# A change to a kernel

A Trainium2 kernel in raw Bass for eight cores. Each change is traced through the code before it is run; then its result is given, and at the end why.

## The inputs

From the reference program:

~~~python
kernel_name = 'mk_decoder_preln_d1_seqx_r4_9e0da5'
~~~

The reference program's inputs, by name, type and shape, before any split over the cores:

~~~text
x: float32 [32, 128, 256]
ctx_1024: float32 [32, 128, 256]
L0_attn_time_decay: float32 [256]
L0_attn_time_first: float32 [256]
L0_attn_time_mix_k: float32 [1, 1, 256]
L0_attn_time_mix_v: float32 [1, 1, 256]
L0_attn_time_mix_r: float32 [1, 1, 256]
L0_attn_W_key: float32 [256, 256]
L0_attn_W_value: float32 [256, 256]
L0_attn_W_receptance: float32 [256, 256]
L0_attn_W_output: float32 [256, 256]
L0_xattn_Wi: float32 [256, 256]
L0_xattn_bi: float32 [256]
L0_xattn_Wg: float32 [256, 256]
L0_xattn_bg: float32 [256]
L0_xattn_A: float32 [256, 256]
L0_xattn_Bm: float32 [256, 256]
L0_xattn_Wo: float32 [256, 256]
L0_xattn_bo: float32 [256]
L0_xattn_decay: float32 [1, 16, 1]
L0_ffn_w_gate: float32 [1024, 256]
L0_ffn_w_up: float32 [1024, 256]
L0_ffn_w_down: float32 [256, 1024]
~~~

## The kernel

This version passes the check below. Parts that the changes do not touch are left out, as marked.

~~~python
from collections import namedtuple
from contextlib import ExitStack
import concourse.bass as bass
from concourse import mybir
F32 = mybir.dt.float32
F16 = mybir.dt.float16
BF16 = mybir.dt.bfloat16
ALU = mybir.AluOpType
ACT = mybir.ActivationFunctionType
AX = mybir.AxisListType
CORES = 8
BATCH, T, D = 32, 128, 256
B = BATCH // CORES
INNER = 1024
P = 128
H = D // P
# ... lines 17 to 31 left out
TOKMAX = SMAX * B
Chunk = namedtuple("Chunk", "c p steps n first end seg set")
def make_chunks():
    out, t, seen = [], 0, {}
    for c, s in enumerate(STEPS):
        k = seen.get(s, 0)
        seen[s] = k + 1
        out.append(Chunk(c, c % 2, s, s * B, t, t + s, s + 1, (s, k % 2)))
        t += s
    return out
CHUNKS = make_chunks()
FIRST, SECOND, LAST = CHUNKS[0], CHUNKS[1], CHUNKS[-1]
SETS = sorted({s.set for s in CHUNKS})
# ... lines 45 to 58 left out
RING_STEPS = sorted([fill_step(j) for j in range(RING_READY, GROUPS)] + [keep_step(j) for j in range(GROUPS)]
                    + [s.end for s in CHUNKS[:-1]])
def ring_done(g):
    return 1 + RING_READY + sum(at <= g for at in RING_STEPS)
COLS = ["decay_rate", "first", "mix_k", "mix_v", "mix_r", "bi", "bg", "retain"]
def wait(eng, sem, value):
    if value > 0:
        eng.wait_ge(sem, value)
def run(step, start, pre, post, late, once, end):
    for piece, *part in start:
        piece(*part)
    for g in range(T):
        if step is not None:
            step(CHUNKS[[s.end > g for s in CHUNKS].index(True)], g)
# ... lines 73 to 75 left out
        for s in CHUNKS[:-1]:
            for at, piece, *part in (late if s.c == NCH - 2 else post):
                if s.end + at == g:
                    piece(s, *part)
        for s in CHUNKS[1:]:
# ... lines 81 to 83 left out
    for piece, *part in end:
# ... lines 85 to 93 left out
def decoder_layer(nc, x_d, ctx_d, cols_d, wk_d, wv_d, wr_d, wo_d, wi_d, wg_d, a_d, bm_d, wx_d,
                  bo_d, gate_d, up_d, down_d, out_d):
    with ExitStack() as ctx:
        def sb(name, shape, dt=F32):
            return ctx.enter_context(nc.sbuf_tensor(name, shape, dt))
        def sem(name):
            return ctx.enter_context(nc.semaphore(name))
        def sems(*names):
            return [sem(n) for n in names]
# ... lines 103 to 107 left out
        ps_a = bank("ps_a")
        ps_x = bank("ps_x")
        ps_f = bank("ps_f")
        ps_gu = pair(bank, "ps_gu")
        ps_ring = bank("ps_ring")
        cols = sb("cols", [P, len(COLS), H])
        wk, wv, wr, wo, wi, wg, wx = (sb(n, [P, H, D]) for n in ("wk", "wv", "wr", "wo", "wi", "wg", "wx"))
        w_now, w_before = ([sb(f"{n}{i}", [P, H, D]) for i in range(3)] for n in ("w_now", "w_before"))
        unmix = sb("unmix", [P, 3, H])
# ... lines 117 to 130 left out
        def seg_tile(name, s):
            return sb(f"{name}_{s[0]}_{s[1]}", [P, H, B, s[0] + 1])
        def step_tile(name, s):
            return sb(f"{name}_{s[0]}_{s[1]}", [P, H, B, s[0]])
        dec_seg = {n: sb(f"dec_seg{n}", [P, H, B, n + 1]) for n in sorted(set(STEPS))}
        kseg, vseg, oseg, aseg, bseg, bvseg, pseg, qseg = (
            {s: seg_tile(n, s) for s in SETS}
            for n in ("kseg", "vseg", "oseg", "aseg", "bseg", "bvseg", "pseg", "qseg"))
        taur1 = step_tile("taur1", FIRST.set)
        dif = [{s: step_tile(f"dif{i}", s) for s in SETS} for i in range(3)]
        taur, ratio, fp, fq, den, rec, num, numg = (
            {s: step_tile(n, s) for s in SETS} for n in ("taur", "ratio", "fp", "fq", "den", "rec", "num", "numg"))
        cin = sb("cin", [P, H, B, T])
        ret_dec = {n: sb(f"ret_dec{n}", [P, H, B, n + 1]) for n in sorted(set(STEPS))}
        cseg, rseg = ({s: seg_tile(n, s) for s in SETS} for n in ("cseg", "rseg"))
        xin = sb("xin", [P, NCH, D])
        x2bo = sb("x2bo", [P, NCH, D])
        xn1, x2, xn2, x3, xc3, ot = (pair(sb, n, [P, D]) for n in ("xn1", "x2", "xn2", "x3", "xc3", "ot"))
# ... lines 149 to 154 stand in the diff
        xqm, xqT = pair(sb, "xqm", [P, D], F16), pair(sb, "xqT", [P, H, P], BF16)
        am3, amc, ramc, qs, sgh, hsc = (pair(sb, n, [P, 1]) for n in ("am3", "amc", "ramc", "qs", "sgh", "hsc"))
        th = pair(sb, "th", [P, UW])
        eg = pair(sb, "eg", [P, UW])
        idle = sb("idle", [P, 1])
        eg_last = sb("eg_last", [P, UNITS, UW])
        hid, hqm = sb("hid", [P, INNER]), sb("hqm", [P, INNER], F16)
        amh, amax, rmax, qh = (sb(n, [P, w]) for n, w in (("amh", UNITS), ("amax", 1), ("rmax", 1), ("qh", 1)))
        hmax, dq = pair(sb, "hmax", [P, 1]), pair(sb, "dq", [P, 1])
        hqT = sb("hqT", [P, NK, P], BF16)
        ld_x = [sem(f"ld_x{c}") for c in range(NCH)]
        ld_small, ld_ctx, ld_bo = sems("ld_small", "ld_ctx", "ld_bo")
        stored = [sem(f"stored{c}") for c in range(NCH)]
        ld_w = {n: sem(f"ld_{n}") for n in ("wk", "wv", "wr", "wo", "wi", "wg", "a", "bm", "wx")}
        ld_ffn = sems("ld_gate", "ld_up", "ld_down")
        zeroed, s_const, s_ident16, s_exp_w, s_cols, s_wdec, s_seg = sems(
            "zeroed", "s_const", "s_ident16", "s_exp_w", "s_cols", "s_wdec", "s_seg")
        s_warm, s_retdec = sem("s_warm"), sem("s_retdec")
        s_sgh, s_hsc, s_dq = sems("s_sgh", "s_hsc", "s_dq")
        s_ab, s_prep, s_ahi, s_alo = sems("s_ab", "s_prep", "s_ahi", "s_alo")
        s_wsum, s_wtot, s_wmean, s_wscale, s_wround, s_wclip, s_wq = sems(
            "s_wsum", "s_wtot", "s_wmean", "s_wscale", "s_wround", "s_wclip", "s_wq")
# ... lines 177 to 182 stand in the diff
        s_dif = sems("s_dif_decay", "s_dif_key", "s_dif_bonus")
        s_kvr = sems("s_k", "s_v", "s_r")
        s_o, s_exp, s_q, s_p, s_bv, carried_o = sems("s_o", "s_exp", "s_q", "s_p", "s_bv", "carried_o")
        carried_q, carried_p, carried_r = sems("carried_q", "carried_p", "carried_r")
        s_fq, s_den, s_rec, s_fp, s_num, s_numg, s_y = sems("s_fq", "s_den", "s_rec", "s_fp", "s_num", "s_numg", "s_y")
        pe_att, s_x2, s_x2bo, pe_xn2T = sems("pe_att", "s_x2", "s_x2bo", "pe_xn2T")
        s_csq, s_retr, s_ret, pe_inp, s_inp, pe_gate, s_tau, s_ginp = sems(
            "s_csq", "s_retr", "s_ret", "pe_inp", "s_inp", "pe_gate", "s_tau", "s_ginp")
        s_hi, s_lo, pe_rec, s_state = sems("s_hi", "s_lo", "pe_rec", "s_state")
        s_ring = sem("s_ring")
        s_taur1, s_silu = sems("s_taur1", "s_silu")
        pe_wx, s_x3, s_am3, s_amc, s_ramc, s_qs, s_xqm, pe_xqT, s_xqT = sems(
            "pe_wx", "s_x3", "s_am3", "s_amc", "s_ramc", "s_qs", "s_xqm", "pe_xqT", "s_xqT")
        pe_gu, s_th, s_eg, s_h, s_amh, s_amax, s_hmax, s_rmax, s_qh = sems(
            "pe_gu", "s_th", "s_eg", "s_h", "s_amh", "s_amax", "s_hmax", "s_rmax", "s_qh")
        pe_hqT, pe_dn, s_out = sems("pe_hqT", "pe_dn", "s_out")
        HALVES = 2
        s_hq, s_hqT = ([sem(f"{n}{q}") for q in range(HALVES)] for n in ("s_hq", "s_hqT"))
        REC_PARTS = [0, 1, 2, 5, 8]
        def hb(t):
            return t.rearrange("p h b t -> p (h b) t")
        def flat(t):
            return t[:].rearrange("p h b t -> p (h b t)")
        def by_tb(t):
            return t.rearrange("p h b t -> p h t b")
        def tokens(t, s):
            return t[:, :, 0:s.n].rearrange("p h (t b) -> p h t b", b=B)
# ... lines 210 to 216 stand in the diff
        def spare_bank(g):
            return ps_rec[1 - CHUNKS[[s.end > g for s in CHUNKS].index(True)].p]
        def hidden_bank(s, u):
            return (*ps_gu, ps_a, ps_x)[u] if s is LAST else ps_gu[u % 2]
        def as_hbt(ps, s):
            return ps[:, 0:H * s.n].rearrange("p (h t b) -> p h b t", h=H, t=s.steps)
        def recs(chunks):
            return (len(REC_PARTS) - 1) * (chunks - 1) + 1 if chunks else 0
        def difference(eng, s, m):
            wait(eng, s_o, s.c + 1)
            before, now = hb(oseg[s.set][:, :, :, 0:s.steps]), hb(oseg[s.set][:, :, :, 1:s.seg])
            k = hb(kseg[s.set][:, :, :, 1:s.seg])
            a, b = ((before, now), (k, now), (before, k))[m]
            eng.tensor_tensor(hb(dif[m][s.set][:]), a, b, ALU.subtract).then_inc(s_dif[m], 1)
        def numerator(eng, s):
# ... lines 232 to 237 stand in the diff
            eng.tensor_tensor(tokens(yT[s.p], s), by_tb(numg[s.set][:]), by_tb(rec[s.set][:]),
                               ALU.mult).then_inc(s_y, 1)
        def normalise(eng, s, k, src, dst):
            n = s.n
            wait(eng, s_rs[k], s.c + 1)
            eng.tensor_scalar(dst, src, mv[k][s.p][0:n, 0:1], rs[k][s.p][0:n, 0:1], ALU.subtract, ALU.mult)\
                .then_inc(s_xn[k], 1)
        def norm1(eng, s):
            normalise(eng, s, 0, xin[0:s.n, s.c, :], xn1[s.p][0:s.n])
        def norm2(eng, s):
            normalise(eng, s, 1, x2[s.p][0:s.n], xn2[s.p][0:s.n])
        def gated_inp(eng, s):
            wait(eng, s_tau, s.c + 1)
            w = slice(0, s.n)
            eng.tensor_tensor(ginp[s.p][:, :, w], tau[s.p][:, :, w], inp[s.p][:, :, w], ALU.mult).then_inc(s_ginp, 1)
        def centre3(eng, s):
            wait(eng, s_mv[2], s.c + 1)
            eng.tensor_scalar(xc3[s.p][0:s.n], x3[s.p][0:s.n], mv[2][s.p][0:s.n, 0:1], None, ALU.subtract)\
                .then_inc(s_xn[2], 1)
        block = ctx.enter_context(nc.Block())
        @block.sync
        def _(sp):
            def load_x(s):
                sp.dma_start(xin[0:s.n, s.c, :], x_d[s.first * B:s.end * B]).then_inc(ld_x[s.c], 16)
            def weight(name, t, src):
# ... lines 263 to 272 stand in the diff
            weight("bm", ab, bm_d)
            sp.dma_start(bo[:], bo_d).then_inc(ld_bo, 16)
            weight("wi", wi, wi_d)
            weight("wg", wg, wg_d)
            for m, src in enumerate((gate_d, up_d, down_d)):
                sp.dma_start(w_in[:, m, :], src).then_inc(ld_ffn[m], 16)
            weight("wx", wx, wx_d)
            for s in CHUNKS[2:]:
                load_x(s)
            for s in CHUNKS:
                sp.wait_ge(s_out, s.c + 1)
                sp.dma_start(out_d[s.first * B:s.end * B], ot[s.p][0:s.n, :]).then_inc(stored[s.c], 16)
            for s in CHUNKS:
                sp.wait_ge(stored[s.c], 16)
        @block.gpsimd
        def _(pool):
# ... lines 289 to 294 left out
            pool.memset(xnT[:, :, 0:B], 0.0)
            first = CHUNKS[0].set
            pool.memset(kseg[first][:, :, :, 0:1], NEG)
            pool.memset(bseg[first][:, :, :, 0:1], 0.0)
            pool.memset(bvseg[first][:, :, :, 0:1], 0.0)
# ... lines 300 to 308 left out
            pool.tensor_scalar(ident16[:], ident[:], 1.0, 0.0, ALU.mult, ALU.add).then_inc(s_ident16, 1)
            def on_pool(piece):
                return lambda s, *part: piece(pool, s, *part)
            def denominator(s):
                wait(pool, s_fq, s.c + 1)
                pool.tensor_scalar(hb(den[s.set][:]), hb(fq[s.set][:]), 2.0, 2.0, ALU.mult, ALU.add).then_inc(s_den, 1)
            def rstd(s, k):
                n = s.n
                wait(pool, s_mv[k], s.c + 1)
                pool.tensor_tensor(ve[k][s.p][0:n], mv[k][s.p][0:n, 1:2], eps[0:n], ALU.add).then_inc(s_ve[k], 1)
                wait(pool, s_ve[k], s.c + 1)
                pool.tensor_tensor(rs[k][s.p][0:n], ve[k][s.p][0:n], nhalf[0:n], ALU.pow).then_inc(s_rs[k], 1)
            def gate_scales(s):
# ... lines 322 to 325 left out
                pool.tensor_scalar(sgh[p][0:n], amc[p][0:n], w_127[0:n, 0:1], 2.0 if s is LAST else 1.0, ALU.mult,
                                   ALU.mult).then_inc(s_sgh, 1)
                wait(pool, s_sgh, s.c + 1)
                pool.tensor_scalar(hsc[p][0:n], amc[p][0:n], w_127[0:n, 1:2],
                                   1.0 if s is LAST else sgh[p][0:n, 0:1], ALU.mult, ALU.mult).then_inc(s_hsc, 1)
# ... lines 331 to 336 left out
            def mix_weights_r(now):
                if now:
                    pool.wait_ge(ld_small, 16)
                    pool.wait_ge(ld_w["wr"], 16)
                else:
                    pool.wait_ge(s_unmix, 1)
                dst, done = (w_now[2], s_w_now[2]) if now else (w_before[2], s_w_before[2])
                for h in range(H):
                    share = cols[:, 4, h:h + 1] if now else unmix[:, 2, h:h + 1]
                    last = pool.tensor_scalar(dst[:, h], wr[:, h], share, 0.0, ALU.mult, ALU.add)
                last.then_inc(done, 1)
            def carry(s, t_from, t_to, ready, done):
                if s.c + 1 == NCH:
                    return
                wait(pool, ready, s.c + 1)
                pool.tensor_copy(hb(t_to[CHUNKS[s.c + 1].set][:, :, :, 0:1]),
                                 hb(t_from[s.set][:, :, :, s.steps:s.seg])).then_inc(done, 1)
# ... lines 354 to 361 stand in the diff
                pool.tensor_tensor(hb(numg[s.set][:]), hb(taur1[:]), hb(num[s.set][:]), ALU.mult).then_inc(s_numg, 1)
            def residual_bias(s):
                if s.c == 0:
                    pool.wait_ge(ld_bo, 16)
                wait(pool, s_x2, s.c + 1)
                pool.tensor_tensor(x2bo[0:s.n, s.c], x2[s.p][0:s.n], bo[0:s.n], ALU.add).then_inc(s_x2bo, 1)
            def ternary(m, j):
                pool.wait_ge(s_wclip, WPIECES * m + j + 1)
                w = slice(j * WP, (j + 1) * WP)
# ... lines 371 to 377 stand in the diff
            ], pre=[
                (-49, rstd, 0), (-30, on_pool(difference), 0), (-29, on_pool(difference), 1),
                (-28, on_pool(difference), 2), (-25, weigh), (-25, denominator), (-21, on_pool(numerator)),
                (-18, on_pool(quotient)), (-13, rstd, 1), (-5, carry, pseg, bvseg, s_p, carried_p), (-4, residual_bias),
                (-3, carry, qseg, bseg, s_q, carried_q), (-3, carry, oseg, kseg, s_o, carried_o),
                (-3, carry, rseg, cseg, s_retr, carried_r),
                (-3, on_pool(gated_inp)),
            ], post=[(5, on_pool(centre3)), (6, rstd, 2), (9, gate_scales), (32, down_scale)],
                late=[(5, on_pool(centre3)), (6, rstd, 2), (9, gate_scales), (26, down_scale)],
                once=[(4, residual_bias, FIRST)]
                + weight_pieces(ternary, TERNARY_AT),
# ... lines 389 to 394 stand in the diff
            def step(s, g):
                k = g - s.first
                wait(act, pe_rec, g + 1)
                if g == 0 or g in RING_STEPS:
                    act.wait_ge(s_ring, ring_done(g))
                if g == T - 1:
                    state = states[s.p][:, :, k * B:(k + 1) * B]
                else:
                    state = triples(g + 1, 1)[:, :, :, 2].rearrange("p b h -> p h b")
                act.activation(state, halves(ps_rec[s.p], s)[:, :, k * B:(k + 1) * B], ACT.Tanh,
                               scale=1.0 / PRE_SCALE).then_inc(s_state, 1)
            def mix_weights_now(i):
                act.wait_ge(ld_w[("wk", "wv")[i]], 16)
                for h in range(H):
                    last = act.activation(w_now[i][:, h], (wk, wv)[i][:, h], ACT.Copy, scale=cols[:, 2 + i, h:h + 1])
                last.then_inc(s_w_now[i], 1)
            def denominator(s):
                wait(act, s_fq, s.c + 1)
                act.activation(den[s.set][:], fq[s.set][:], ACT.Copy, scale=2.0, bias=2.0).then_inc(s_den, 1)
            def square_ctx(s):
                if s.c == 0:
                    act.wait_ge(ld_ctx, 16)
                act.activation(hb(cseg[s.set][:, :, :, 1:s.seg]), hb(cin[:, :, :, s.first:s.end]), ACT.Square)\
# ... lines 418 to 423 stand in the diff
                wait(act, pe_kvr[0], s.c + 1)
                act.activation(kseg[s.set][:, :, :, 1:s.seg], as_hbt(kvr_bank(s, 0), s), ACT.Copy).then_inc(s_kvr[0], 1)
            def evac_v(s):
                wait(act, pe_kvr[1], s.c + 1)
                act.activation(vseg[s.set][:, :, :, 1:s.seg], as_hbt(kvr_bank(s, 1), s), ACT.Copy).then_inc(s_kvr[1], 1)
            def evac_r(s):
                wait(act, pe_kvr[2], s.c + 1)
                act.activation(taur[s.set][:], as_hbt(kvr_bank(s, 2), s), ACT.Tanh, scale=0.5).then_inc(s_kvr[2], 1)
            def one_more(s):
                wait(act, s_kvr[2], s.c + 1)
                act.activation(taur1[:], taur[s.set][:], ACT.Copy, bias=1.0).then_inc(s_taur1, 1)
            def exp_decay(s):
# ... lines 436 to 438 left out
                for h in range(H):
                    last = act.activation(aseg[s.set][:, h, :, 1:s.seg], dif[0][s.set][:, h], ACT.Exp,
                                          bias=wdec[:, h:h + 1])
                last.then_inc(s_exp, 1)
            def exp_key(s):
                wait(act, s_dif[1], s.c + 1)
                act.activation(hb(bseg[s.set][:, :, :, 1:s.seg]), hb(dif[1][s.set][:]), ACT.Exp).then_inc(s_exp, 1)
            def exp_bonus(s):
                wait(act, s_dif[2], s.c + 1)
                for h in range(H):
                    last = act.activation(ratio[s.set][:, h], dif[2][s.set][:, h], ACT.Exp, bias=nfirst[:, h:h + 1])
                last.then_inc(s_exp, 1)
            def evac_inp(s):
                wait(act, pe_inp, s.c + 1)
                for h in range(H):
                    last = act.activation(inp[s.p][:, h, 0:s.n], halves(ps_x, s)[:, h], ACT.Identity,
                                          bias=cols[:, 5, h:h + 1])
                last.then_inc(s_inp, 1)
            def evac_gate(s):
                wait(act, pe_gate, s.c + 1)
                for h in range(H):
                    last = act.activation(tau[s.p][:, h, 0:s.n], halves(ps_x, s)[:, h], ACT.Tanh,
# ... lines 461 to 477 left out
            def evac_xq(s):
                wait(act, pe_xqT, s.c + 1)
                act.activation(xqT[s.p][:, :, 0:s.n], halves(ps_f, s), ACT.Identity, bias=nmagic16[:, 0:1])\
# ... lines 481 to 498 left out
                wait(act, pe_hqT, HALVES * (s.c - 1) + q + 1)
                w = slice(q * INNER // HALVES, (q + 1) * INNER // HALVES)
                act.activation(hqm[0:s.n, w], hid[0:s.n, w], ACT.Identity, scale=qh[0:s.n, 0:1],
                               bias=magic16[0:s.n, 0:1]).then_inc(s_hq[q], 1)
            def evac_hq(s, q):
                k = NK // HALVES
                wait(act, pe_hqT, HALVES * s.c + q + 1)
                wait(act, pe_dn, s.c)
                act.activation(hqT[:, k * q:k * (q + 1), 0:s.n],
# ... lines 508 to 515 stand in the diff
            ], pre=[
                (-47, evac_norm), (-33, evac_k), (-20, square_ctx), (-29, exp_decay), (-28, exp_key), (-27, exp_bonus), (-26, evac_v),
                (-21, evac_r), (-7, evac_inp), (-4, evac_gate),
            ], post=[
                (9, quantise_x), (11, evac_xq), (14, silu_tanh, 0), (15, silu_tanh, 1), (19, silu_tanh, 2),
                (26, silu_tanh, 3),
                (32, quantise_h, 0), (33, quantise_h, 1), (34, evac_hq, 0), (39, evac_hq, 1),
            ], late=[
                (9, quantise_x), (11, evac_xq), (14, silu_tanh, 0), (15, silu_tanh, 1), (19, silu_tanh, 2),
                (20, silu_tanh, 3), (26, quantise_h, 0), (27, quantise_h, 1), (28, evac_hq, 0), (29, evac_hq, 1),
            ], once=weight_pieces(weight_sum, SUM_AT, SUM_SCALAR) + weight_pieces(round_weights, ROUND_AT), end=[
# ... lines 527 to 529 left out
        def _(dve):
# ... lines 531 to 540 left out
            def step(s, g):
# ... lines 542 to 545 left out
                dve.scalar_tensor_tensor(out=gs_hi[q][:, :, :, 2],
                                         in0=tau[s.p][:, :, k * B:(k + 1) * B].rearrange("p h b -> p b h"), scalar=1.0,
                                         in1=triples(g, 1)[:, :, :, 2], op0=ALU.add, op1=ALU.mult).then_inc(s_hi, 1)
# ... lines 549 to 553 left out
            def fill(j):
                g = GROUP * j
                s = CHUNKS[[s.end > g for s in CHUNKS].index(True)]
                k = (g - s.first) * B
# ... lines 558 to 560 left out
                dve.tensor_scalar(triples(g, GROUP)[:, :, :, 1].rearrange("p b h -> p h b"),
                                  tau[s.p][:, :, k:k + GROUP * B], 1.0, None, ALU.add).then_inc(s_ring, 1)
            def keep(first, last):
                s = CHUNKS[[s.end >= first for s in CHUNKS].index(True)]
                n = last - first + 1
                k = (first - 1 - s.first) * B
                dve.tensor_copy(states[s.p][:, :, k:k + n * B],
                                triples(first, n)[:, :, :, 2].rearrange("p b h -> p h b")).then_inc(s_ring, 1)
            def keep_group(j):
                g = GROUP * j
                keep(g + (g in [0] + [s.end for s in CHUNKS]), g + GROUP - 1)
            def constants():
# ... lines 573 to 575 left out
                dve.tensor_scalar(nfirst[:], cols[:, 1, :], -1.0, None, ALU.mult)
                dve.tensor_scalar(bgh[:], cols[:, 6, :], 0.5, None, ALU.mult)
                dve.tensor_scalar(wdec[:], wdec[:], -1.0, None, ALU.mult).then_inc(s_wdec, 1)
                dve.wait_ge(s_wdec, 1)
                for n in dec_seg:
                    for h in range(H):
                        dve.tensor_scalar(dec_seg[n][:, h, :, 1:], dec_seg[n][:, h, :, 1:], wdec[:, h:h + 1], None,
                                          ALU.add)
                    last = dve.memset(dec_seg[n][:, :, :, 0:1], NEG)
                last.then_inc(s_seg, 1)
            def retention_decay():
                dve.wait_ge(s_retdec, len(ret_dec))
                for n in ret_dec:
                    for h in range(H):
                        last = dve.tensor_scalar(ret_dec[n][:, h, :, 1:], ret_dec[n][:, h, :, 1:], cols[:, 7, h:h + 1],
                                                 None, ALU.add)
                last.then_inc(s_seg, 1)
            def retention(s):
# ... lines 594 to 597 left out
                dve.tensor_tensor_scan(flat(rseg[s.set]), flat(ret_dec[s.steps]), flat(cseg[s.set]), 0.0,
                                       ALU.mult, ALU.add).then_inc(s_retr, 1)
            def recurrence_weights(part):
                if part == 0:
                    dve.wait_ge(ld_w["a"], 16)
                    dve.wait_ge(ld_w["bm"], 16)
                    dve.scalar_tensor_tensor(out=ab[:], in0=a32[:], scalar=0.5, in1=ab[:], op0=ALU.mult, op1=ALU.add)\
# ... lines 605 to 616 left out
            def weight_sum(m, j):
                dve.wait_ge(ld_ffn[m], 16)
                dve.tensor_reduce(w_sum[:, m, j:j + 1], w_in[:, m, j * WP:(j + 1) * WP], AX.X, ALU.add,
                                  apply_absolute_value=True).then_inc(s_wsum_vector, 1)
            def weight_totals(m0, m1):
                dve.wait_ge(s_wsum, len([m for m, _ in SUM_START + SUM_SCALAR if m < m1]))
                dve.wait_ge(s_wsum_vector, len([m for m, _ in SUM_VECTOR if m < m1]))
                dve.tensor_reduce(w_tot[:, m0:m1], w_sum[:, m0:m1, :], AX.X, ALU.add).then_inc(s_wpart, 1)
            def weight_scales(m0, m1):
                k = 1 if m0 == 0 else 2
                dve.wait_ge(s_wtot, k)
                dve.tensor_scalar(w_mean[:, m0:m1], ps_gu[0][:, m0:m1], 1.0 / (INNER * D), Q_MIN, ALU.mult, ALU.max)\
# ... lines 629 to 638 left out
            def stats(s, k, src):
                n = s.n
                dve.bn_stats(st[k][s.p][0:n], src).then_inc(s_st[k], 1)
                wait(dve, s_st[k], s.c + 1)
                dve.bn_aggr(mv[k][s.p][0:n], st[k][s.p][0:n]).then_inc(s_mv[k], 1)
            def on_dve(piece):
                return lambda s: piece(dve, s)
            def stats1(s):
                wait(dve, ld_x[s.c], 16)
                stats(s, 0, xin[0:s.n, s.c, :])
# ... lines 649 to 654 stand in the diff
                for h in range(H):
                    last = dve.tensor_scalar(w_before[i][:, h], (wk, wv)[i][:, h], unmix[:, i, h:h + 1], None, ALU.mult)
                last.then_inc(s_w_before[i], 1)
            def scan_max(s):
                if s.c == 0:
                    dve.wait_ge(s_seg, 3)
                wait(dve, s_kvr[0], s.c + 1)
                wait(dve, carried_o, s.c)
                dve.tensor_tensor_scan(flat(oseg[s.set]), flat(dec_seg[s.steps]), flat(kseg[s.set]), 0.0,
                                       ALU.add, ALU.max).then_inc(s_o, 1)
            def scan_q(s):
                wait(dve, s_exp, 3 * s.c + 2)
                wait(dve, carried_q, s.c)
                dve.tensor_tensor_scan(flat(qseg[s.set]), flat(aseg[s.set]), flat(bseg[s.set]), 0.0,
                                       ALU.mult, ALU.add).then_inc(s_q, 1)
            def scan_p(s):
                wait(dve, s_bv, s.c + 1)
                wait(dve, carried_p, s.c)
                dve.tensor_tensor_scan(flat(pseg[s.set]), flat(aseg[s.set]), flat(bvseg[s.set]), 0.0,
                                       ALU.mult, ALU.add).then_inc(s_p, 1)
            def bonus_q(s):
                wait(dve, s_exp, 3 * s.c + 3)
                wait(dve, s_q, s.c + 1)
                dve.scalar_tensor_tensor(out=hb(fq[s.set][:]), in0=hb(ratio[s.set][:]), scalar=RATIO_MAX,
                                         in1=hb(qseg[s.set][:, :, :, 0:s.steps]), op0=ALU.min, op1=ALU.mult)\
                    .then_inc(s_fq, 1)
            def bonus_p(s):
                wait(dve, s_p, s.c + 1)
                dve.scalar_tensor_tensor(out=hb(fp[s.set][:]), in0=hb(ratio[s.set][:]), scalar=RATIO_MAX,
                                         in1=hb(pseg[s.set][:, :, :, 0:s.steps]), op0=ALU.min, op1=ALU.mult)\
                    .then_inc(s_fp, 1)
            def reciprocal(s, j):
                wait(dve, s_den, s.c + 1)
                a, b = REC_PARTS[j:j + 2] if s.c else (REC_PARTS[0], REC_PARTS[-1])
                w = slice(*(H * B * s.steps * i // REC_PARTS[-1] for i in (a, b)))
                dve.reciprocal(flat(rec[s.set])[:, w], flat(den[s.set])[:, w])\
                    .then_inc(s_rec, 1)
            def gate_y(s):
                wait(dve, s_kvr[2], s.c + 1)
                wait(dve, s_num, s.c + 1)
                dve.scalar_tensor_tensor(out=hb(numg[s.set][:]), in0=hb(taur[s.set][:]), scalar=1.0,
                                         in1=hb(num[s.set][:]), op0=ALU.add, op1=ALU.mult).then_inc(s_numg, 1)
            def residual1(s):
                wait(dve, pe_att, s.c + 1)
                wait(dve, s_x2bo, s.c - 1)
                dve.tensor_tensor(x2[s.p][0:s.n], xin[0:s.n, s.c, :], ps_x[0:s.n, 0:D], ALU.add).then_inc(s_x2, 1)
# ... lines 701 to 703 left out
            def retained(s):
                wait(dve, pe_xn2T, s.c + 1)
                wait(dve, s_retr, s.c + 1)
                dve.tensor_tensor(tokens(ret[s.p], s),
                                  ps_x[:, 0:H * s.n].rearrange("p (h t b) -> p h t b", h=H, b=B),
                                  by_tb(rseg[s.set][:, :, :, 1:s.seg]), ALU.mult).then_inc(s_ret, 1)
            def residual2(s):
                wait(dve, pe_wx, s.c + 1)
                wait(dve, s_x2bo, s.c + 1)
                dve.tensor_tensor(x3[s.p][0:s.n], ps_f[0:s.n, 0:D], x2bo[0:s.n, s.c], ALU.add).then_inc(s_x3, 1)
# ... lines 714 to 731 left out
            def quantise_x(s):
                wait(dve, s_qs, s.c + 1)
                dve.tensor_scalar(xqm[s.p][0:s.n], xc3[s.p][0:s.n], qs[s.p][0:s.n, 0:1], MAGIC16, ALU.mult, ALU.add)\
                    .then_inc(s_xqm, 1)
            def gate_silu(s, u):
                wait(dve, s_th, UNITS * s.c + u + 1)
                wait(dve, s_h, UNITS * s.c + u - 1)
                dve.scalar_tensor_tensor(out=eg[u % 2][0:s.n], in0=th[u % 2][0:s.n], scalar=1.0,
                                         in1=hidden_bank(s, u)[0:s.n, 0:UW], op0=ALU.add, op1=ALU.mult)\
# ... lines 741 to 771 left out
            def residual3(s):
# ... lines 773 to 776 left out
                dve.scalar_tensor_tensor(out=ot[s.p][0:s.n], in0=ps_x[0:s.n, 0:D], scalar=dq[s.p][0:s.n, 0:1],
                                         in1=x3[s.p][0:s.n], op0=ALU.mult, op1=ALU.add).then_inc(s_out, 1)
            def quantise_h1(s):
                q = HALVES - 1
                wait(dve, s_qh, s.c + 1)
                wait(dve, pe_hqT, HALVES * s.c)
                w = slice(q * INNER // HALVES, (q + 1) * INNER // HALVES)
                dve.tensor_scalar(hqm[0:s.n, w], hid[0:s.n, w], qh[0:s.n, 0:1], MAGIC16, ALU.mult, ALU.add)\
                    .then_inc(s_hq[q], 1)
            def evac_hq1(s):
                q, k = HALVES - 1, NK // HALVES
                wait(dve, pe_hqT, HALVES * (s.c + 1))
                wait(dve, pe_dn, s.c)
                dve.tensor_scalar(hqT[:, k * q:k * (q + 1), 0:s.n],
# ... lines 791 to 800 stand in the diff
                (fill, 0),
            ], pre=[
                (-50, stats1), (-48, on_dve(norm1)), (-31, scan_max), (-26, scan_q), (-25, bonus_q), (-23, scan_p),
                (-23, reciprocal, 0), (-22, bonus_p), (-22, reciprocal, 1), (-21, reciprocal, 2),
                (-20, reciprocal, 3), (-19, gate_y), (-17, retention),
                (-15, residual1), (-14, stats2), (-12, on_dve(norm2)), (-10, retained),
            ], post=[
                (2, residual2), (3, stats3), (7, absmax3), (8, scales3),
                (16, gate_silu, 0), (17, hidden, 0), (19, gate_silu, 1), (19, hidden_max, 0), (20, hidden, 1),
                (21, hidden_max, 1), (21, gate_silu, 2), (22, hidden, 2), (23, hidden_max, 2), (28, gate_silu, 3),
# ... lines 811 to 816 left out
            ], once=[
# ... lines 818 to 821 left out
                + [(s.end, keep, s.end, s.end) for s in CHUNKS[:-1]]
                + weight_pieces(weight_sum, SUM_AT_VECTOR, SUM_VECTOR) + weight_pieces(clip_weights, CLIP_AT), end=[
# ... lines 824 to 829 left out
        def _(pe):
            pe.wait_ge(s_warm, 1)
            def keep_warm(n, spare=ps_rec[1], add=False):
                for a in range(0, n, WARM_N):
                    w = min(WARM_N, n - a)
                    pe.matmul(spare[:, 0:w], warm[:, 0:P], warm[:, 0:w], start=not add, stop=True,
                              skip_group_check=add)
            pe.wait_ge(s_ident16, 1)
            def step(s, g):
# ... lines 839 to 841 left out
                def out(m):
                    return ps_rec[s.p][:, m * s.n + k * B:m * s.n + (k + 1) * B]
# ... lines 844 to 846 left out
                for m in range(H):
                    for k2 in range(H):
                        for w in (a_hi, a_lo):
                            pe.matmul(out(m), w[:, k2, m * P:(m + 1) * P], gs_hi[q][:, :, k2, 2], start=False,
                                      stop=False, skip_group_check=True)
                wait(pe, s_lo, g)
                for m in range(H):
                    for k2 in range(H):
                        last = pe.matmul(out(m), a_hi[:, k2, m * P:(m + 1) * P], gs_lo[q][:, :, k2, 2], start=False,
                                         stop=(k2 == H - 1), skip_group_check=True)
                last.then_inc(pe_rec, 1)
            def transposes(dst, src, s):
                for h in range(H):
                    last = pe.transpose(dst[:, h * s.n:(h + 1) * s.n], src[0:s.n, h * P:(h + 1) * P],
                                        ident[0:s.n, 0:s.n])
                return last
            def project(dst, w, src, s, m):
                for k in range(H):
                    last = pe.matmul(halves(dst, s)[:, m], w[:, k, m * P:(m + 1) * P], src[:, k, 0:s.n],
                                     start=(k == 0), stop=(k == H - 1))
                return last
            def project_tokens(dst, w, src, s, k):
# ... lines 869 to 879 stand in the diff
                w = (w_before if before else w_now)[i]
                a = s.first * B + (0 if before else B)
                for k in range(H):
                    last = pe.matmul(kvr_bank(s, i)[:, m * s.n:(m + 1) * s.n], w[:, k, m * P:(m + 1) * P],
                                     xnT[:, k, a:a + s.n], start=(not before and k == 0), stop=(before and k == H - 1))
                if m == H - 1 and before:
                    last.then_inc(pe_kvr[i], 1)
            def att_out(s, k):
                if k == 0:
                    if s.c == 0:
                        pe.wait_ge(ld_w["wo"], 16)
# ... lines 891 to 894 left out
                last = project_tokens(ps_x, wo, yT[s.p], s, k)
                if k == H - 1:
                    last.then_inc(pe_att, 1)
            def norm2_T(s):
                wait(pe, s_xn[1], s.c + 1)
                transposes(ps_x, xn2[s.p], s).then_inc(pe_xn2T, 1)
            def inp_mm(s, m):
                if m == 0:
                    if s.c == 0:
                        pe.wait_ge(ld_w["wi"], 16)
                    wait(pe, s_ret, s.c + 1)
                last = project(ps_x, wi, ret[s.p], s, m)
                if m == H - 1:
                    last.then_inc(pe_inp, 1)
            def gate_mm(s, m):
                if m == 0:
                    if s.c == 0:
                        pe.wait_ge(ld_w["wg"], 16)
                    wait(pe, s_inp, s.c + 1)
                last = project(ps_x, wg, inp[s.p], s, m)
                if m == H - 1:
                    last.then_inc(pe_gate, 1)
            def preactivation(s, gated, m):
                if m == 0:
# ... lines 919 to 922 left out
                    else:
                        wait(pe, s_state, CHUNKS[s.c - 1].first)
                w, src = ((ab, inp), (an, ginp))[gated]
                for k in range(H):
                    last = pe.matmul(halves(ps_rec[s.p], s)[:, m], w[:, k, m * P:(m + 1) * P], src[s.p][:, k, 0:s.n],
                                     start=(not gated and m == 0 and k == 0), stop=False, skip_group_check=True)
                if s is FIRST and gated and m == H - 1:
                    last.then_inc(pe_rec, 1)
            def state_out(s, k):
                if k == 0:
                    if s.c == 0:
                        pe.wait_ge(ld_w["wx"], 16)
                    if s is LAST:
                        pe.wait_ge(s_state, T)
                    pe.wait_ge(s_ring, ring_done(s.end))
                    wait(pe, s_xqT, s.c)
                last = project_tokens(ps_f, wx, states[s.p], s, k)
                if k == H - 1:
                    last.then_inc(pe_wx, 1)
            def weight_total(m0, m1):
                pe.wait_ge(s_wpart, 1 if m0 == 0 else 2)
                pe.matmul(ps_gu[0][:, m0:m1], ones[:], w_tot[:, m0:m1], start=True, stop=True).then_inc(s_wtot, 1)
            def xq_T(s):
                wait(pe, s_xqm, s.c + 1)
                for h in range(H):
                    last = pe.matmul(ps_f[:, h * s.n:(h + 1) * s.n], xqm[s.p][0:s.n, h * P:(h + 1) * P],
                                     ident16[0:s.n, 0:s.n], start=True, stop=True)
                last.then_inc(pe_xqT, 1)
            def gate_up(s, u):
# ... lines 952 to 958 left out
                elif s is not LAST:
# ... lines 960 to 966 left out
            def hidden_T(s, q):
                wait(pe, s_hq[q], s.c + 1)
                for k in range(NK // HALVES):
                    c = q * NK // HALVES + k
                    last = pe.matmul(ps_gu[q][:, k * s.n:(k + 1) * s.n], hqm[0:s.n, c * P:(c + 1) * P],
                                     ident16[0:s.n, 0:s.n], start=True, stop=True)
                last.then_inc(pe_hqT, 1)
            def down(s, q):
                if q == 0:
# ... lines 976 to 978 left out
                    if s is LAST:
                        wait(pe, s_h, UNITS * NCH)
                wait(pe, s_hqT[q], s.c + 1)
                for k in range(q * NK // HALVES, (q + 1) * NK // HALVES):
                    last = pe.matmul(ps_x[0:s.n, 0:D], hqT[:, k, 0:s.n], w_q[:, 2, k * D:(k + 1) * D],
# ... lines 984 to 1005 left out
            def all_kvr(s, i):
                return [(kvr, s, i, m, before) for m in range(H) for before in (False, True)]
# ... lines 1008 to 1010 left out
                       down: INNER // HALVES // P * D}
            placed = [(s.first + at, columns[piece]) for s in CHUNKS[1:] for at, piece, *_ in pre]
            placed += [(s.end + at, columns[piece]) for s in CHUNKS[:-1]
                       for at, piece, *_ in (late if s.c == NCH - 2 else post)]
            weight_sums = [(14, weight_total, 0, 2), (17, weight_total, 2, 3)]
            placed += [(at, columns[piece]) for at, piece, *_ in weight_sums]
            once = list(weight_sums)
            for g in range(T):
                missing = BUSY - sum(n for at, n in placed if at == g)
                if missing > 0:
# ... lines 1021 to 1027 stand in the diff
                (inp_mm, FIRST, 1), (keep_warm, WARM_N), (gate_mm, FIRST, 0), (gate_mm, FIRST, 1),
                (preactivation, FIRST, 0, 0), (preactivation, FIRST, 0, 1),
                (preactivation, FIRST, 1, 0), (preactivation, FIRST, 1, 1),
            ], pre=pre, post=post, late=late, once=once, end=[
                (state_out, LAST, 0), (state_out, LAST, 1), (keep_warm, 12 * WARM_N, ps_rec[0]), (xq_T, LAST),
                (keep_warm, 2 * WARM_N, ps_rec[0]), (gate_up, LAST, 0), (gate_up, LAST, 1), (gate_up, LAST, 2), (gate_up, LAST, 3),
                (keep_warm, 19 * WARM_N, ps_rec[0]), (hidden_T, LAST, 0), (hidden_T, LAST, 1), (keep_warm, 2 * WARM_N, ps_rec[0]),
                (down, LAST, 0), (down, LAST, 1)])
def kernel(**inputs):
    import numpy as np
# ... lines 1038 to 1045 left out
    cols = [get[a_ + "time_decay"], get[a_ + "time_first"], get[a_ + "time_mix_k"], get[a_ + "time_mix_v"],
            get[a_ + "time_mix_r"], get[x_ + "bi"], get[x_ + "bg"],
            np.repeat(get[x_ + "decay"].reshape(-1), D // get[x_ + "decay"].size)]
    shared = {
        "cols": np.stack([half_cols(c.reshape(-1)) for c in cols], axis=1),
        "wk": by_rows(get[a_ + "W_key"]), "wv": by_rows(get[a_ + "W_value"]),
# ... lines 1052 to 1060 left out
    for core in range(CORES):
        mine = slice(core * B, (core + 1) * B)
        feeds.append({
            "in_x": np.ascontiguousarray(get["x"][mine].transpose(1, 0, 2).reshape(T * B, D)),
            "in_ctx": np.ascontiguousarray(get["ctx_1024"][mine].reshape(B, T, H, P).transpose(3, 2, 0, 1)),
            **shared})
    nc = bacc.Bacc("TRN2", target_bir_lowering=False, num_devices=CORES)
    names = ["x", "ctx", "cols", "wk", "wv", "wr", "wo", "wi", "wg", "a", "bm", "wx", "bo", "gate", "up", "down"]
    args = [nc.dram_tensor(f"in_{n}", feeds[0][f"in_{n}"].shape, F32, kind="ExternalInput").ap() for n in names]
    out = nc.dram_tensor("out", (T * B, D), F32, kind="ExternalOutput").ap()
    decoder_layer(nc, *args, out)
    r = run_bass_kernel_spmd(nc, feeds, core_ids=list(range(CORES)))
    y = [r.results[c]["out"].reshape(T, B, D).transpose(1, 0, 2) for c in range(CORES)]
    return np.concatenate(y, axis=0)
~~~

## The check

Each version is built for the chip and then run in the instruction-level simulator with its race detector on. The run must end, and the outputs must be finite and agree with the reference within bounds. A version can fail by a data race, a semaphore race, a deadlock, NaN or inf, wrong values, a read of memory that it has not written, or a refusal by the build. The simulator fills memory that was never written with NaN and refuses most reads of bytes that still belong to an earlier tile.

## Change 1, to the kernel above

~~~diff
--- before.py
+++ after.py
@@ -149,6 +149,7 @@
         st, mv, ve, rs = ([pair(sb, f"{n}{k}", [P, w]) for k in range(3)]
                           for n, w in (("st", 6), ("mv", 2), ("ve", 1), ("rs", 1)))
         xnT = sb("xnT", [P, H, B + T * B])
+        xk_now, xkT = (sb(n, [P, H, FIRST.n]) for n in ("xk_now", "xkT"))
         yT, ret, inp, tau, ginp = (pair(sb, n, [P, H, TOKMAX]) for n in ("yT", "ret", "inp", "tau", "ginp"))
         states = pair(sb, "states", [P, H, TOKMAX])
         gs_hi, gs_lo = pair(sb, "gs_hi", [P, B, H, 3], F16), pair(sb, "gs_lo", [P, B, H, 3], F16)
@@ -177,6 +178,7 @@
         s_wpart, s_wsum_vector = sems("s_wpart", "s_wsum_vector")
         s_st, s_mv, s_ve, s_rs, s_xn = ([sem(f"{n}{k}") for k in range(3)]
                                         for n in ("s_st", "s_mv", "s_ve", "s_rs", "s_xn"))
+        s_xk_now, s_xkT, s_xnT_half = sems("s_xk_now", "s_xkT", "s_xnT_half")
         pe_xnT, s_xnT, s_unmix = sems("pe_xnT", "s_xnT", "s_unmix")
         s_w_now, s_w_before = ([sem(f"{n}_{i}") for i in "kvr"] for n in ("s_w_now", "s_w_before"))
         pe_kvr = sems("pe_k", "pe_v", "pe_r")
@@ -210,7 +212,7 @@
         def halves(ps, s):
             return ps[:, 0:H * s.n].rearrange("p (h n) -> p h n", h=H)
         def kvr_bank(s, i):
-            return (ps_a, ps_f, ps_gu[0])[i] if s.c == 0 else ps_a
+            return (ps_x, ps_f, ps_gu[0])[i] if s.c == 0 else ps_a
         def triples(first, n):
             a = first % RING * B * H * 3
             return ps_ring[:, a:a + n * B * H * 3].rearrange("p (b h i) -> p b h i", h=H, i=3)
@@ -232,6 +234,9 @@
             wait(eng, s_fp, s.c + 1)
             eng.tensor_tensor(hb(num[s.set][:]), hb(fp[s.set][:]), hb(vseg[s.set][:, :, :, 1:s.seg]),
                                ALU.add).then_inc(s_num, 1)
+        def weighted(eng, s):
+            eng.tensor_tensor(hb(bvseg[s.set][:, :, :, 1:s.seg]), hb(bseg[s.set][:, :, :, 1:s.seg]),
+                              hb(vseg[s.set][:, :, :, 1:s.seg]), ALU.mult).then_inc(s_bv, 1)
         def quotient(eng, s):
             wait(eng, s_numg, s.c + 1)
             wait(eng, s_rec, recs(s.c + 1))
@@ -263,10 +268,9 @@
                 sp.dma_start(t[:], src).then_inc(ld_w[name], 16)
             load_x(CHUNKS[0])
             sp.dma_start(cols[:], cols_d).then_inc(ld_small, 16)
-            weight("wk", wk, wk_d)
             weight("wv", wv, wv_d)
+            load_x(CHUNKS[1])
             weight("wr", wr, wr_d)
-            load_x(CHUNKS[1])
             sp.dma_start(cin[:], ctx_d).then_inc(ld_ctx, 16)
             weight("wo", wo, wo_d)
             weight("a", a32, a_d)
@@ -354,8 +358,7 @@
             def weigh(s):
                 wait(pool, s_exp, 3 * s.c + 2)
                 wait(pool, s_kvr[1], s.c + 1)
-                pool.tensor_tensor(hb(bvseg[s.set][:, :, :, 1:s.seg]), hb(bseg[s.set][:, :, :, 1:s.seg]),
-                                   hb(vseg[s.set][:, :, :, 1:s.seg]), ALU.mult).then_inc(s_bv, 1)
+                weighted(pool, s)
             def gate_y(s):
                 wait(pool, s_taur1, s.c + 1)
                 wait(pool, s_num, s.c + 1)
@@ -371,7 +374,7 @@
                 pool.tensor_scalar(w_q[:, m, w], w_in[:, m, w], -MAGIC, 1.0, ALU.add, ALU.mult).then_inc(s_wq, 1)
             run(None, start=[
                 (rstd, FIRST, 0), (mix_weights_r, True), (mix_weights_r, False), (rstd, SECOND, 0),
-                (weigh, FIRST), (numerator, pool, FIRST), (gate_y, FIRST),
+                (numerator, pool, FIRST), (gate_y, FIRST),
                 (carry, FIRST, oseg, kseg, s_o, carried_o), (carry, FIRST, qseg, bseg, s_q, carried_q),
                 (carry, FIRST, pseg, bvseg, s_p, carried_p), (rstd, FIRST, 1),
                 (carry, FIRST, rseg, cseg, s_retr, carried_r),
@@ -389,6 +392,7 @@
                 end=[(rstd, LAST, 2), (gate_scales, LAST), (down_scale, LAST)])
         @block.scalar
         def _(act):
+            act.dma_start(wk[:], wk_d).then_inc(ld_w["wk"], 16)
             act.wait_ge(ld_small, 16)
             act.activation(wdec[:], cols[:, 0, :], ACT.Exp).then_inc(s_exp_w, 1)
             act.wait_ge(s_ident16, 1)
@@ -418,6 +422,10 @@
                     .then_inc(s_csq, 1)
             def evac_norm(s):
                 wait(act, pe_xnT, s.c + 1)
+                if s is FIRST:
+                    act.activation(xnT[:, 0, B:B + s.end * B], halves(ps_a, s)[:, 0], ACT.Copy).then_inc(s_xnT_half, 1)
+                    act.activation(xnT[:, 1, B:B + s.end * B], halves(ps_a, s)[:, 1], ACT.Copy).then_inc(s_xnT, 1)
+                    return
                 act.activation(xnT[:, :, B + s.first * B:B + s.end * B], halves(ps_a, s), ACT.Copy)\
                     .then_inc(s_xnT, 1)
             def evac_k(s):
@@ -508,8 +516,8 @@
                                ps_gu[q][:, 0:k * s.n].rearrange("p (k n) -> p k n", k=k),
                                ACT.Identity, bias=nmagic16[:, 0:1]).then_inc(s_hqT[q], 1)
             run(step, start=[
-                (mix_weights_now, 0), (evac_norm, FIRST), (mix_weights_now, 1), (evac_k, FIRST),
-                (exp_decay, FIRST), (evac_v, FIRST), (exp_key, FIRST), (exp_bonus, FIRST), (denominator, FIRST),
+                (evac_norm, FIRST), (mix_weights_now, 1), (mix_weights_now, 0), (evac_k, FIRST),
+                (exp_decay, FIRST), (exp_key, FIRST), (exp_bonus, FIRST), (evac_v, FIRST), (denominator, FIRST),
                 (evac_norm, SECOND), (evac_r, FIRST), (one_more, FIRST), (square_ctx, FIRST),
             ] + [(weight_sum, *mj) for mj in SUM_START] + [
                 (evac_k, SECOND), (evac_inp, FIRST), (evac_gate, FIRST),
@@ -649,6 +657,19 @@
             def unmixed():
                 dve.wait_ge(ld_small, 16)
                 dve.tensor_scalar(unmix[:], cols[:, 2:5, :], -1.0, 1.0, ALU.mult, ALU.add).then_inc(s_unmix, 1)
+            def mix_keys(s):
+                dve.wait_ge(s_unmix, 1)
+                for h in range(H):
+                    dve.wait_ge((s_xnT_half, s_xnT)[h], 1)
+                    dve.tensor_scalar(xk_now[:, h], xnT[:, h, B:B + s.n], cols[:, 2, h:h + 1], None, ALU.mult)\
+                        .then_inc(s_xk_now, 1)
+                    dve.wait_ge(s_xk_now, h + 1)
+                    dve.scalar_tensor_tensor(out=xkT[:, h], in0=xnT[:, h, 0:s.n], scalar=unmix[:, 0, h:h + 1],
+                                             in1=xk_now[:, h], op0=ALU.mult, op1=ALU.add).then_inc(s_xkT, 1)
+            def weigh(s):
+                wait(dve, s_exp, 3 * s.c + 2)
+                wait(dve, s_kvr[1], s.c + 1)
+                weighted(dve, s)
             def mix_weights_before(i):
                 dve.wait_ge(s_unmix, 1)
                 dve.wait_ge(ld_w[("wk", "wv")[i]], 16)
@@ -791,10 +812,12 @@
                                   ps_gu[q][:, 0:k * s.n].rearrange("p (k n) -> p k n", k=k), -MAGIC16, None, ALU.add)\
                     .then_inc(s_hqT[q], 1)
             run(step, start=[
-                (stats1, FIRST), (unmixed,), (norm1, dve, FIRST), (mix_weights_before, 0), (constants,),
-                (mix_weights_before, 1), (retention_decay,), (stats1, SECOND), (scan_max, FIRST),
+                (stats1, FIRST), (unmixed,), (norm1, dve, FIRST), (constants,),
+                (mix_keys, FIRST), (mix_weights_before, 1), (mix_weights_before, 0),
+                (retention_decay,), (stats1, SECOND), (scan_max, FIRST),
                 (difference, dve, FIRST, 0), (difference, dve, FIRST, 1), (difference, dve, FIRST, 2),
-                (norm1, dve, SECOND), (scan_q, FIRST), (bonus_q, FIRST), (scan_p, FIRST), (bonus_p, FIRST),
+                (norm1, dve, SECOND), (scan_q, FIRST), (bonus_q, FIRST), (weigh, FIRST), (scan_p, FIRST),
+                (bonus_p, FIRST),
                 (reciprocal, FIRST, 0), (quotient, dve, FIRST), (retention, FIRST), (residual1, FIRST),
                 (stats2, FIRST), (norm2, dve, FIRST), (retained, FIRST), (recurrence_weights, 0),
                 (recurrence_weights, 1), (recurrence_weights, 2), (recurrence_weights, 3), (gated_inp, dve, FIRST),
@@ -869,11 +892,20 @@
                 return pe.matmul(dst[0:s.n, 0:D], src[:, k, 0:s.n], w[:, k, :], start=(k == 0), stop=(k == H - 1))
             def norm1_T(s):
                 wait(pe, s_xn[0], s.c + 1)
-                wait(pe, *((s_kvr[0], 1) if s is SECOND else (s_kvr[2], s.c)))
+                wait(pe, *((s_xnT, 1) if s is SECOND else (s_kvr[2], s.c)))
                 transposes(ps_a, xn1[s.p], s).then_inc(pe_xnT, 1)
+            def mixed_keys(s, k):
+                if k == 0:
+                    pe.wait_ge(ld_w["wk"], 16)
+                wait(pe, s_xkT, k + 1)
+                for m in range(H):
+                    last = pe.matmul(halves(kvr_bank(s, 0), s)[:, m], wk[:, k, m * P:(m + 1) * P], xkT[:, k],
+                                     start=(k == 0 and m == 0), stop=(k == H - 1), skip_group_check=True)
+                if k == H - 1:
+                    last.then_inc(pe_kvr[0], 1)
             def kvr(s, i, m, before):
                 if m == 0 and not before:
-                    if s.c == 0:
+                    if s.c == (i == 0):
                         pe.wait_ge(s_w_now[i], 1)
                         pe.wait_ge(s_w_before[i], 1)
                     wait(pe, *((s_xnT, s.c + 1), (s_kvr[0], s.c + 1), (s_kvr[1], s.c + 1))[i if s.c else 0])
@@ -1021,7 +1053,7 @@
                     once.append((g, keep_warm, missing, spare_bank(g),
                                  any(s.first - 5 <= g < s.first for s in CHUNKS[1:])))
             run(step, start=[(norm1_T, FIRST)]
-                + all_kvr(FIRST, 0) + all_kvr(FIRST, 1) + all_kvr(FIRST, 2)
+                + [(mixed_keys, FIRST, 0), (mixed_keys, FIRST, 1)] + all_kvr(FIRST, 1) + all_kvr(FIRST, 2)
                 + [(norm1_T, SECOND), (keep_warm, 2 * WARM_N)] + all_kvr(SECOND, 0)
                 + [(keep_warm, 4 * WARM_N), (att_out, FIRST, 0), (att_out, FIRST, 1),
                 (keep_warm, 6 * WARM_N), (norm2_T, FIRST), (keep_warm, 2 * WARM_N), (inp_mm, FIRST, 0),
~~~

### Trace

1. The hunks in order.
- New SBUF tiles `xk_now`, `xkT`, each [128, H, FIRST.n] fp32.
- New semaphores `s_xk_now`, `s_xkT`, `s_xnT_half`.
- `kvr_bank` for chunk 0, i = 0 moves from `ps_a` to `ps_x`.
- `weighted(eng, s)` is factored out. It writes `bvseg` and increments `s_bv`.
- On sync, `wk` leaves the queue and `load_x(CHUNKS[1])` moves ahead of `wr`.
- Pool `weigh` calls `weighted`, and `(weigh, FIRST)` leaves the Pool start list.
- ACT issues the `wk` DMA. `evac_norm(FIRST)` splits into two halves, and the start list is reordered.
- DVE gains `mix_keys` and `weigh`, and its start list is reordered.
- PE: `norm1_T(SECOND)` waits on `s_xnT`, `mixed_keys` replaces `all_kvr(FIRST, 0)`, and the weight-wait condition in `kvr` changes.

2. Arithmetic of the new keys. H = 256 // 128 = 2. Previously k was w_now·x plus w_before·shifted x, with w_now = `wk` times `cols[:, 2, h]` and w_before = `wk` times `unmix[:, 0, h]`. Both factors belong to the contraction row. Now `xk_now[:, h]` = `xnT[:, h, B:B + s.n]` times `cols[:, 2, h:h+1]`, and `xkT` adds `xnT[:, h, 0:s.n]` times `unmix[:, 0, h:h+1]`. For FIRST, the old `before` slice started at a = 0 and the `now` slice at a = B. Same offsets and shares, so the product is equal up to fp32 rounding.

3. Are the bytes that `mix_keys` reads written and ordered?
- Columns B onwards, h = 0: the ACT half increments `s_xnT_half`, and DVE waits for 1. For h = 1, DVE waits `s_xnT` ≥ 1.
- Columns 0:B come from `pool.memset(xnT[:, :, 0:B], 0.0)`, formerly read by PE and now by DVE. Pool issues that memset before the instruction that increments `s_ident16`. PE waits on `s_ident16`, then transposes, increments `pe_xnT`, and ACT and DVE follow. The chain reaches DVE.
- `cols`: `unmixed` on DVE waits `ld_small` 16. `unmix`: `dve.wait_ge(s_unmix, 1)`.
- `xk_now` is read back by the next DVE instruction. The Trainium skill's VectorE page warns that the drain does not make such a read safe, but `dve.wait_ge(s_xk_now, h + 1)` stands between: 1 for h = 0, 2 for h = 1. Closed.

4. PE side. `mixed_keys` waits `ld_w["wk"]` 16, then `s_xkT` 1 for k = 0 and 2 for k = 1. Does the interleaved accumulation lose a half? Issue order is (k0,m0,start), (k0,m1), (k1,m0), (k1,m1). As the Trainium skill's PSUM page states, `first_mm` clears the bits of the whole bank over the written quadrants. So (k0,m0) clears and writes columns 0:n; (k0,m1) finds clear bits in n:2n and overwrites; both k1 products add. Correct, with no second start to clear anything. `pe_kvr[0]` rises once, to 1, which `evac_k(FIRST)` awaits. Its `as_hbt` layout, h at stride s.n, matches `halves`.

5. Banks. `evac_k(FIRST)` reads `ps_x` through the same `kvr_bank`. The next `ps_x` writer in the PE list is `att_out(FIRST)`. Its wait lines are left out; it consumes `yT`, whose production goes back through `s_numg`, `s_num`, `s_fp`, `s_exp`, `s_dif`, `s_o` to `scan_max`, which waits `s_kvr[0]`. `ps_a`: FIRST now places only its transposes there. `norm1_T(SECOND)` waits `s_xnT` 1, raised by the second ACT half. Could the first half still be reading? ACT is strict FIFO by the skill, and `mix_keys` on DVE also waits on `s_xnT_half` before `stats1(SECOND)`. `norm1_T(SECOND)` needs `s_xn[0]` 2, which DVE raises only after that, so PE inherits both halves. This suspicion closes without leaning on FIFO at all.

6. `kvr` waits. The test `s.c == (i == 0)`: chunk 0 with i = 1 or 2 gives 0 == False, true. Chunk 1 with i = 0 gives 1 == True, true. Chunk 1 with i = 1 is false, already waited for. So `w_now[0]` and `w_before[0]` are guarded at `all_kvr(SECOND, 0)`, their first reader. That also waits `s_xnT` 2, so `ps_a` has been read out before k overwrites it.

7. Removed Pool `weigh(FIRST)`: which waits go with it? Pool loses `s_exp` 2 and `s_kvr[1]` 1. Pool's `numerator(FIRST)` then reads `vseg`. It waits `s_fp` 1, raised by DVE `bonus_p`, after DVE `weigh` waited `s_kvr[1]` 1. Order is inherited. On DVE, `weigh` also waits `s_exp` 2, covering `bseg`. `scan_p` waits `s_bv` 1 after the DVE product. Column 0 of `bvseg[first]` is a Pool memset, ahead of `s_ident16`, hence ordered to DVE as in step 3.

8. Does `s_bv` now have two incrementers that can meet one wait? DVE raises it to 1; Pool raises it for SECOND and later. Pool's `weigh(SECOND)` waits `s_exp` 5, which needs SECOND's differences and so `s_o` 2 from DVE `scan_max(SECOND)`, issued after `scan_p(FIRST)` passed its wait. Pool cannot satisfy that wait early. The increments are totally ordered.

9. Cycle search over the start lists.
- ACT: `evac_norm` needs the PE transposes, which need DVE `norm1` and Pool `rstd`; both precede anything new. The mixes for 1 and 0 need only DMAs. `evac_k` needs `mixed_keys`, which needs DVE `mix_keys`, already fed.
- `exp_decay`, `exp_key`, `exp_bonus` need DVE's three differences. Between those and `scan_q`, DVE has `norm1(SECOND)`, needing Pool `rstd(SECOND)`. Pool gets there after `mix_weights_r`, with `s_mv` from `stats1(SECOND)`, earlier on DVE.
- DVE `weigh` needs `evac_v`, now after `exp_bonus`; that needs PE v, which needs `s_w_now[1]` and `s_w_before[1]`, both issued earlier.
- ACT `denominator` needs `s_fq` from `bonus_q`, which precedes DVE `weigh`. `evac_norm(SECOND)` follows. No cycle.

10. DMA and legality. `ld_w["wk"]` has one incrementer, the ACT queue DMA, by 16. Its waiters (ACT, DVE, PE) each wait for the full 16. A plain DMA from ACT is allowed. Both inputs of the new `scalar_tensor_tensor` are full-partition SBUF tiles starting at partition 0. Pool touches no PSUM. The two tiles grow SBUF by 16·FIRST.n bytes per partition, small; the total cannot be formed.

11. Later reuse. A later `exp_key` or `evac_v` into FIRST's set could overwrite `bseg` or `vseg` under DVE `weigh`. ACT reaches those only after later `s_dif` values, which follow DVE `scan_max` issued after `weigh`. Closed.

12. Forecast: no fault found. The riskiest new access is DVE reading `xnT` columns while ACT fills the other half, closed by `dve.wait_ge((s_xnT_half, s_xnT)[h], 1)`. The left-out waits of `att_out` remain the residue of doubt. The version should pass.

Verdict before the run: it passes the check (chance of passing: 88 in 100).

### Result

The version passed the check. It also gave the right result on a Trainium2 chip.

## Why change 1 passed

A near version failed with a data race:

~~~text
PsumBankConflict: PSUM bank conflict (core 0): Activation READ(ps_a) and the earlier DVE READ(ps_a) both use PSUM bank 2, partitions 0-31, and nothing orders them: the earlier instruction is DVE instruction #19 and engine Activation is only synchronized with DVE instructions through #11.
[cut]
~~~

From that version to this one:

~~~diff
--- before.py
+++ after.py
@@ -213,5 +213,5 @@
             return ps[:, 0:H * s.n].rearrange("p (h n) -> p h n", h=H)
         def kvr_bank(s, i):
-            return (ps_a, ps_f, ps_gu[0])[i] if s.c == 0 else ps_a
+            return (ps_x, ps_f, ps_gu[0])[i] if s.c == 0 else ps_a
         def triples(first, n):
             a = first % RING * B * H * 3
@@ -658,14 +658,11 @@
                 dve.wait_ge(ld_small, 16)
                 dve.tensor_scalar(unmix[:], cols[:, 2:5, :], -1.0, 1.0, ALU.mult, ALU.add).then_inc(s_unmix, 1)
-            def keys_now(s):
-                wait(dve, pe_xnT, s.c + 1)
-                for h in range(H):
-                    last = dve.tensor_scalar(xk_now[:, h], halves(ps_a, s)[:, h], cols[:, 2, h:h + 1], None, ALU.mult)
-                last.then_inc(s_xk_now, 1)
             def mix_keys(s):
                 dve.wait_ge(s_unmix, 1)
-                dve.wait_ge(s_xk_now, 1)
                 for h in range(H):
                     dve.wait_ge((s_xnT_half, s_xnT)[h], 1)
+                    dve.tensor_scalar(xk_now[:, h], xnT[:, h, B:B + s.n], cols[:, 2, h:h + 1], None, ALU.mult)\
+                        .then_inc(s_xk_now, 1)
+                    dve.wait_ge(s_xk_now, h + 1)
                     dve.scalar_tensor_tensor(out=xkT[:, h], in0=xnT[:, h, 0:s.n], scalar=unmix[:, 0, h:h + 1],
                                              in1=xk_now[:, h], op0=ALU.mult, op1=ALU.add).then_inc(s_xkT, 1)
@@ -817,5 +814,5 @@
             run(step, start=[
                 (stats1, FIRST), (unmixed,), (norm1, dve, FIRST), (constants,),
-                (keys_now, FIRST), (mix_keys, FIRST), (mix_weights_before, 1), (mix_weights_before, 0),
+                (mix_keys, FIRST), (mix_weights_before, 1), (mix_weights_before, 0),
                 (retention_decay,), (stats1, SECOND), (scan_max, FIRST),
                 (difference, dve, FIRST, 0), (difference, dve, FIRST, 1), (difference, dve, FIRST, 2),
@@ -896,5 +893,5 @@
             def norm1_T(s):
                 wait(pe, s_xn[0], s.c + 1)
-                wait(pe, *((s_kvr[0], 1) if s is SECOND else (s_kvr[2], s.c)))
+                wait(pe, *((s_xnT, 1) if s is SECOND else (s_kvr[2], s.c)))
                 transposes(ps_a, xn1[s.p], s).then_inc(pe_xnT, 1)
             def mixed_keys(s, k):
~~~

The easiest break was the source from which DVE takes the chunk-0 values for `xk_now`. Here `mix_keys` reads SBUF: `dve.tensor_scalar(xk_now[:, h], xnT[:, h, B:B + s.n], ...)`, after `dve.wait_ge((s_xnT_half, s_xnT)[h], 1)`. ACT raises those counts as each half of `xnT` is written, so each DVE read follows its write, and DVE does not touch `ps_a` here.

The near version had `keys_now`, which read `halves(ps_a, s)[:, h]` on DVE after waiting only for `pe_xnT`. ACT's `evac_norm` reads `ps_a` after the same `pe_xnT` wait, so nothing ordered the two readers. The message names a DVE READ(ps_a), instruction #19, and an Activation READ(ps_a) on bank 2, partitions 0-31. Which lines these are is likely, not printed: `keys_now` against `evac_norm(FIRST)`. A later `evac_k` read would come after `s_xkT` and so after `keys_now`.

The rule is in the message and in the Trainium skill's PSUM page: two engines on one bank and 32-partition quadrant must be ordered, read against read included. In the passing version `xk_now` is read back by the next DVE instruction only after `dve.wait_ge(s_xk_now, h + 1)`. The near version was not run on a chip.

The trace in hindsight. Step 3 decided it: it found that `mix_keys` reads `xnT` behind `s_xnT_half` and `s_xnT`, and that `xk_now` has its own wait. Step 3 is false in one phrase, "formerly read by PE and now by DVE": PE still reads columns 0:B, because `all_kvr(FIRST, 1)` and `all_kvr(FIRST, 2)` run `before` with a = 0. The DVE read is additional. Step 5 rested on `att_out` waits that are left out, and step 12 kept that as its doubt; the simulator pass found no race there, without showing those lines. The trace did not ask whether ACT and DVE might read one PSUM bank together, the near version's fault, but its step 3 facts exclude that pair here.

To carry over. When a change gives a second engine a use for values in a PSUM bank that another engine is evacuating, check that the two reads are ordered, or that the second engine reads the SBUF copy behind the evacuation's semaphore.
